# Reordered post-lookup step schedule of the DLRM tower, with coarser slicing of the low-part split on VectorE

A Trainium2 kernel in raw Bass, reviewed for correctness before it was run.

## The reference

~~~python
import numpy as np
import jax
import jax.numpy as jnp
def _softmax(x, axis=-1):
    return jax.nn.softmax(x, axis=axis)
def _gelu(x):
    return jax.nn.gelu(x, approximate=True)
def _silu(x):
    return jax.nn.silu(x)
def _sigmoid(x):
    return jax.nn.sigmoid(x)
def _layernorm(x, axis=-1, eps=1e-05):
    m = jnp.mean(x, axis=axis, keepdims=True)
    v = jnp.var(x, axis=axis, keepdims=True)
    return (x - m) / jnp.sqrt(v + eps)
def _scatter_add(tgt, idx, src, axis=0):
    return tgt.at[idx].add(src)
def _segment_sum(src, seg, n):
    return jax.ops.segment_sum(src, seg, n)
kernel_name = 'mk_dlrm_tower_d1_rec_r8_d3a3b1'
def setup_inputs(seed: int=0):
    np.random.seed(seed)
    _w = jnp.asarray
    def _rec_inputs():
        import jax
        import jax.numpy as jnp
        _tk = jax.random.key(seed)
        ids = jnp.stack([jax.random.randint(jax.random.fold_in(_tk, 200 + f), (512,), 0, v, jnp.int32) for f, v in enumerate([12500, 12500, 125000, 12500, 1000, 12500, 1000, 1250, 1250, 12500, 1250, 1000, 12500, 1000, 1250, 1250, 12500, 1000, 12500, 1250, 1000, 1250, 1250, 1250, 1250, 1000])], axis=1)
        tbl_0 = 0.05 * jax.random.normal(jax.random.fold_in(_tk, 500 + 0), (12500, 128), jnp.float32)
        tbl_1 = 0.05 * jax.random.normal(jax.random.fold_in(_tk, 500 + 1), (12500, 128), jnp.float32)
        tbl_2 = 0.05 * jax.random.normal(jax.random.fold_in(_tk, 500 + 2), (125000, 128), jnp.float32)
        tbl_3 = 0.05 * jax.random.normal(jax.random.fold_in(_tk, 500 + 3), (12500, 128), jnp.float32)
        tbl_4 = 0.05 * jax.random.normal(jax.random.fold_in(_tk, 500 + 4), (1000, 128), jnp.float32)
        tbl_5 = 0.05 * jax.random.normal(jax.random.fold_in(_tk, 500 + 5), (12500, 128), jnp.float32)
        tbl_6 = 0.05 * jax.random.normal(jax.random.fold_in(_tk, 500 + 6), (1000, 128), jnp.float32)
        tbl_7 = 0.05 * jax.random.normal(jax.random.fold_in(_tk, 500 + 7), (1250, 128), jnp.float32)
        tbl_8 = 0.05 * jax.random.normal(jax.random.fold_in(_tk, 500 + 8), (1250, 128), jnp.float32)
        tbl_9 = 0.05 * jax.random.normal(jax.random.fold_in(_tk, 500 + 9), (12500, 128), jnp.float32)
        tbl_10 = 0.05 * jax.random.normal(jax.random.fold_in(_tk, 500 + 10), (1250, 128), jnp.float32)
        tbl_11 = 0.05 * jax.random.normal(jax.random.fold_in(_tk, 500 + 11), (1000, 128), jnp.float32)
        tbl_12 = 0.05 * jax.random.normal(jax.random.fold_in(_tk, 500 + 12), (12500, 128), jnp.float32)
        tbl_13 = 0.05 * jax.random.normal(jax.random.fold_in(_tk, 500 + 13), (1000, 128), jnp.float32)
        tbl_14 = 0.05 * jax.random.normal(jax.random.fold_in(_tk, 500 + 14), (1250, 128), jnp.float32)
        tbl_15 = 0.05 * jax.random.normal(jax.random.fold_in(_tk, 500 + 15), (1250, 128), jnp.float32)
        tbl_16 = 0.05 * jax.random.normal(jax.random.fold_in(_tk, 500 + 16), (12500, 128), jnp.float32)
        tbl_17 = 0.05 * jax.random.normal(jax.random.fold_in(_tk, 500 + 17), (1000, 128), jnp.float32)
        tbl_18 = 0.05 * jax.random.normal(jax.random.fold_in(_tk, 500 + 18), (12500, 128), jnp.float32)
        tbl_19 = 0.05 * jax.random.normal(jax.random.fold_in(_tk, 500 + 19), (1250, 128), jnp.float32)
        tbl_20 = 0.05 * jax.random.normal(jax.random.fold_in(_tk, 500 + 20), (1000, 128), jnp.float32)
        tbl_21 = 0.05 * jax.random.normal(jax.random.fold_in(_tk, 500 + 21), (1250, 128), jnp.float32)
        tbl_22 = 0.05 * jax.random.normal(jax.random.fold_in(_tk, 500 + 22), (1250, 128), jnp.float32)
        tbl_23 = 0.05 * jax.random.normal(jax.random.fold_in(_tk, 500 + 23), (1250, 128), jnp.float32)
        tbl_24 = 0.05 * jax.random.normal(jax.random.fold_in(_tk, 500 + 24), (1250, 128), jnp.float32)
        tbl_25 = 0.05 * jax.random.normal(jax.random.fold_in(_tk, 500 + 25), (1000, 128), jnp.float32)
        _rk = jax.random.fold_in(_tk, 7)
        r_dense_features = -0.000292821 + 1.00034 * jax.random.normal(jax.random.fold_in(_rk, 101), (512, 128), jnp.float32)
        W_top1 = 0.0405887 * jax.random.normal(jax.random.fold_in(_tk, 801), (607, 512), jnp.float32)
        W_top2 = 0.0441942 * jax.random.normal(jax.random.fold_in(_tk, 802), (512, 256), jnp.float32)
        W_top3 = 0.0625 * jax.random.normal(jax.random.fold_in(_tk, 803), (256, 1), jnp.float32)
        b_top1 = jnp.zeros((512,), jnp.float32)
        b_top2 = jnp.zeros((256,), jnp.float32)
        return (r_dense_features, ids, tbl_0, tbl_1, tbl_2, tbl_3, tbl_4, tbl_5, tbl_6, tbl_7, tbl_8, tbl_9, tbl_10, tbl_11, tbl_12, tbl_13, tbl_14, tbl_15, tbl_16, tbl_17, tbl_18, tbl_19, tbl_20, tbl_21, tbl_22, tbl_23, tbl_24, tbl_25, W_top1, b_top1, W_top2, b_top2, W_top3)
    r_dense_features, ids, tbl_0, tbl_1, tbl_2, tbl_3, tbl_4, tbl_5, tbl_6, tbl_7, tbl_8, tbl_9, tbl_10, tbl_11, tbl_12, tbl_13, tbl_14, tbl_15, tbl_16, tbl_17, tbl_18, tbl_19, tbl_20, tbl_21, tbl_22, tbl_23, tbl_24, tbl_25, W_top1, b_top1, W_top2, b_top2, W_top3 = _rec_inputs()
    def _L0_rec_setup():
        import jax, jax.numpy as jnp
        import numpy as np
        F = 26
        _TRIU_I, _TRIU_J = np.triu_indices(F + 1, k=1)
        key = jax.random.key(seed)
        k1, k2 = jax.random.split(key)
        B, D = (4096, 128)
        dense_features = jax.random.normal(k1, (B, D), dtype=jnp.float32)
        sparse_features = jax.random.normal(k2, (B, F, D), dtype=jnp.float32)
        return {'dense_features': dense_features, 'sparse_features': sparse_features}
    _L0_rec_all = _L0_rec_setup()
    _L0_rec_in = {k: v for k, v in _L0_rec_all.items() if k in ()}
    del _L0_rec_all
    return {'r_dense_features': r_dense_features, 'ids': ids, 'tbl_0': tbl_0, 'tbl_1': tbl_1, 'tbl_2': tbl_2, 'tbl_3': tbl_3, 'tbl_4': tbl_4, 'tbl_5': tbl_5, 'tbl_6': tbl_6, 'tbl_7': tbl_7, 'tbl_8': tbl_8, 'tbl_9': tbl_9, 'tbl_10': tbl_10, 'tbl_11': tbl_11, 'tbl_12': tbl_12, 'tbl_13': tbl_13, 'tbl_14': tbl_14, 'tbl_15': tbl_15, 'tbl_16': tbl_16, 'tbl_17': tbl_17, 'tbl_18': tbl_18, 'tbl_19': tbl_19, 'tbl_20': tbl_20, 'tbl_21': tbl_21, 'tbl_22': tbl_22, 'tbl_23': tbl_23, 'tbl_24': tbl_24, 'tbl_25': tbl_25, 'W_top1': W_top1, 'b_top1': b_top1, 'W_top2': W_top2, 'b_top2': b_top2, 'W_top3': W_top3}
def reference(r_dense_features, ids, tbl_0, tbl_1, tbl_2, tbl_3, tbl_4, tbl_5, tbl_6, tbl_7, tbl_8, tbl_9, tbl_10, tbl_11, tbl_12, tbl_13, tbl_14, tbl_15, tbl_16, tbl_17, tbl_18, tbl_19, tbl_20, tbl_21, tbl_22, tbl_23, tbl_24, tbl_25, W_top1, b_top1, W_top2, b_top2, W_top3):
    import jax
    import jax.numpy as jnp
    def _L0_rec_ref(dense_features, sparse_features):
        import jax, jax.numpy as jnp
        import numpy as np
        F = 26
        _TRIU_I, _TRIU_J = np.triu_indices(F + 1, k=1)
        combined = jnp.concatenate([dense_features[:, None, :], sparse_features], axis=1)
        interactions = jnp.einsum('bfd,bgd->bfg', combined, combined)
        interactions_flat = interactions[:, _TRIU_I, _TRIU_J]
        return jnp.concatenate([dense_features, interactions_flat], axis=1)
    e = jnp.stack([tbl_0[ids[:, 0]], tbl_1[ids[:, 1]], tbl_2[ids[:, 2]], tbl_3[ids[:, 3]], tbl_4[ids[:, 4]], tbl_5[ids[:, 5]], tbl_6[ids[:, 6]], tbl_7[ids[:, 7]], tbl_8[ids[:, 8]], tbl_9[ids[:, 9]], tbl_10[ids[:, 10]], tbl_11[ids[:, 11]], tbl_12[ids[:, 12]], tbl_13[ids[:, 13]], tbl_14[ids[:, 14]], tbl_15[ids[:, 15]], tbl_16[ids[:, 16]], tbl_17[ids[:, 17]], tbl_18[ids[:, 18]], tbl_19[ids[:, 19]], tbl_20[ids[:, 20]], tbl_21[ids[:, 21]], tbl_22[ids[:, 22]], tbl_23[ids[:, 23]], tbl_24[ids[:, 24]], tbl_25[ids[:, 25]]], axis=1)
    z = _L0_rec_ref(r_dense_features, e)
    z = z.reshape(z.shape[0], -1)
    h = jnp.concatenate([z, r_dense_features], axis=1)
    h = jnp.maximum(h @ W_top1 + b_top1, 0.0)
    h = jnp.maximum(h @ W_top2 + b_top2, 0.0)
    y = h @ W_top3
    return y
_drawn_inputs = setup_inputs
def setup_inputs(seed=0):
    import zlib
    import numpy as np
    out = dict(_drawn_inputs(seed))
    spreads = {'b_top1': (0.0, 0.1), 'b_top2': (0.0, 0.1)}
    factors = {}
    for name, (base, spread) in spreads.items():
        noise = np.random.default_rng([zlib.crc32(name.encode()), seed]).standard_normal(out[name].shape)
        drawn = base * np.exp(spread * noise) if base else spread * noise
        out[name] = jnp.asarray(drawn.astype(out[name].dtype))
    for name, factor in factors.items():
        out[name] = (out[name] * factor).astype(out[name].dtype)
    return out
~~~

## The kernel before

This version passed the check below.

~~~python
import concourse.bass as bass
from concourse import mybir
from contextlib import ExitStack
N_TABLES = 26
NF = N_TABLES + 1
B, D = 512, 128
P = 128
TILES = B // P
H1, H2 = 512, 256
ROWS = [12500, 12500, 125000, 12500, 1000, 12500, 1000, 1250, 1250, 12500, 1250, 1000, 12500, 1000, 1250, 1250,
        12500, 1000, 12500, 1250, 1000, 1250, 1250, 1250, 1250, 1000]
SMALL = [4, 6, 11, 13, 17, 20, 25, 7, 8, 10]
GATHERED = [t for t in range(N_TABLES) if t not in SMALL]
TP_ROWS = 125
SPREAD = TP_ROWS // 16 * 16
MAX_CHUNKS = max(ROWS[t] for t in SMALL) // TP_ROWS
ORDER = [0] + [t + 1 for t in GATHERED] + [t + 1 for t in SMALL]
POS_GATHERED, POS_SMALL = 1, 1 + len(GATHERED)
GROUPS = [(t, f, min(f + 4, len(GATHERED))) for t in range(TILES) for f in range(0, len(GATHERED), 4)]
GROUPS_BEFORE = [sum(g[0] < t for g in GROUPS) for t in range(TILES + 1)]
DIAGS = (NF - 1) // 2
PAIRS = DIAGS * NF
CHUNKS = 3
CHUNK = PAIRS // CHUNKS
SQ = 32
SPAN = NF + DIAGS
def pair_rows():
    rows = []
    for d in range(1, DIAGS + 1):
        for f in range(NF):
            i, j = sorted((ORDER[f], ORDER[(f + d) % NF]))
            rows.append(D + i * NF - i * (i + 1) // 2 + (j - i - 1))
    return rows
def dlrm_tower(nc, ids, ids_small, dense, tables, w_dense, w_pairs, b1, w2, b2, w3, ident_src, rownum_src, out):
    fp32, fp32r, i16, i32, u32 = (mybir.dt.float32, mybir.dt.float32r, mybir.dt.int16, mybir.dt.int32,
                                  mybir.dt.uint32)
    ALU, ACT = mybir.AluOpType, mybir.ActivationFunctionType
    K = len(SMALL)
    NG = len(GATHERED)
    RAWS, SPLITS, HOTS, ACT_HOTS = 5, 3, 9, 3
    FIRST_PARTS = [(0, 2), (2, 4), (4, 8)]
    LOW_SLICES = 4
    WARM_UPS = 8
    WEIGHT_LOADS = 6
    ID_LOADS = [(0, 1), (1, 2), (2, 4), (4, 7), (7, K)]
    with ExitStack() as ctx:
        def sb(name, shape, dt=fp32):
            return ctx.enter_context(nc.sbuf_tensor(name, shape, dt))
        def ps(name, shape):
            return ctx.enter_context(nc.psum_tensor(name, shape, fp32))
        def sem(name):
            return ctx.enter_context(nc.semaphore(name))
        idx = sb("idx", [P, TILES, N_TABLES], i32)
        ident = sb("ident", [P, P])
        rownum = sb("rownum", [P, 2 * MAX_CHUNKS])
        ids_rep = sb("ids_rep", [P, K, B], i16)
        raw = sb("raw", [P, RAWS, MAX_CHUNKS * D])
        hi = sb("hi", [TP_ROWS, SPLITS, MAX_CHUNKS * D], fp32r)
        lo = sb("lo", [TP_ROWS, SPLITS, MAX_CHUNKS * D], fp32r)
        hot = sb("hot", [TP_ROWS, HOTS, B], fp32r)
        act_hot = sb("act_hot", [TP_ROWS, ACT_HOTS, B], fp32r)
        distance = sb("distance", [TP_ROWS, B])
        rows = sb("rows", [P, TILES, NG, D])
        dense_sb = sb("dense_sb", [P, TILES, D])
        dense_t = sb("dense_t", [D, B])
        feat = sb("feat", [D, B, NF])
        pairs = sb("pairs", [P, 2, CHUNKS, P])
        wds = sb("wds", [P, H1])
        b2_sb = sb("b2_sb", [P, H2 // P])
        w3_sb = sb("w3_sb", [P, H2 // P])
        y = sb("y", [1, B])
        warm = sb("warm", [P, 4 * P], mybir.dt.bfloat16)
        SLOT = (K - RAWS) % RAWS
        spent = raw[:, SLOT:SLOT + 2, :].rearrange("p s n -> p (s n)")
        wp = spent[0:CHUNK + 1, 0:CHUNKS * H1].rearrange("p (c n) -> p c n", c=CHUNKS)
        wd = spent[:, CHUNKS * H1:(CHUNKS + 2) * H1].rearrange("p (a n) -> p a n", a=2)
        w2_sb = raw[:, (SLOT + 2) % RAWS, 0:H1 // P * H2].rearrange("p (k n) -> p k n", k=H1 // P)
        h2 = raw[:, (SLOT + 2) % RAWS, H1 // P * H2:H1 // P * H2 + H2]
        gram_t = raw[:, (SLOT + 3) % RAWS, :]
        pairs_s = raw[:, (SLOT + 4) % RAWS, 0:2 * PAIRS].rearrange("p (a n) -> p a n", a=2)
        h1 = raw[:, (SLOT + 4) % RAWS, 2 * PAIRS:2 * PAIRS + H1]
        turn_ps = ps("turn_ps", [P, 2, 4 * P])
        gram_a = ps("gram_a", [P, SQ * SQ])
        gram_b = ps("gram_b", [P, SQ * SQ])
        mlp_ps = ps("mlp_ps", [P, 2, 4 * P])
        gram_ps = [gram_a, gram_b]
        idx_in = sem("idx_in")
        const_in = sem("const_in")
        dense_in = sem("dense_in")
        weights_in = sem("weights_in")
        rownum_in = sem("rownum_in")
        ids_in = [sem(f"ids_in{i}") for i in range(len(ID_LOADS))]
        low_in = sem("low_in")
        first_in = sem("first_in")
        part_in = [sem(f"part_in{i}") for i in range(len(FIRST_PARTS) + 2)]
        table_in = [sem(f"table_in{k}") for k in range(K)]
        rows_in = [sem(f"rows_in{n}") for n in range(len(GROUPS))]
        hi_done = sem("hi_done")
        lo_done = sem("lo_done")
        hot_done = sem("hot_done")
        hot_used = sem("hot_used")
        distance_done = sem("distance_done")
        act_hot_done = sem("act_hot_done")
        act_hot_used = sem("act_hot_used")
        look_out = sem("look_out")
        turn_done = sem("turn_done")
        turn_out = sem("turn_out")
        dense_out = sem("dense_out")
        warm_cleared = sem("warm_cleared")
        ones_done = sem("ones_done")
        wsum_done = sem("wsum_done")
        gram_done = sem("gram_done")
        gram_half = sem("gram_half")
        gram_out = sem("gram_out")
        picked = sem("picked")
        picked_act = sem("picked_act")
        chunk_out = sem("chunk_out")
        h1_act, h1_dve = sem("h1_act"), sem("h1_dve")
        h2_act, h2_dve = sem("h2_act"), sem("h2_dve")
        h1_done, h1_out = sem("h1_done"), sem("h1_out")
        h2_done, h2_out = sem("h2_done"), sem("h2_out")
        y_done, y_out = sem("y_done"), sem("y_out")
        stored = sem("stored")
        def chunks(k):
            return ROWS[SMALL[k]] // TP_ROWS
        def parts(k):
            if k == 0:
                return [(c0 * D, c1 * D) for c0, c1 in FIRST_PARTS]
            w = chunks(k) * D
            return [(0, w // 2), (w // 2, w)] if k == 1 else [(0, w)]
        def loads_of(k):
            return [i for i, (k0, k1) in enumerate(ID_LOADS) if k0 <= k < k1][0]
        LAST_PAIR = (K - 1) // 2
        def look_banks(pair):
            return gram_ps[(LAST_PAIR - pair + 1) % 2]
        LOOK_COPIES = LAST_PAIR + 2
        PARTS_BEFORE = [sum(len(parts(i)) for i in range(k)) for k in range(K + 1)]
        def row_column(k, c):
            return MAX_CHUNKS + c if chunks(k) == MAX_CHUNKS else c
        def skewed_gram(first, end):
            whole = gram_t[:, :]
            return bass.AP(whole.tensor, whole.offset + SQ + (SQ + 1) * first,
                           [whole.ap[0], [SQ, DIAGS], [SQ + 1, end - first]])
        def picked_pairs(t, first, end):
            return pairs_s[:, t % 2, :].rearrange("p (d f) -> p d f", f=NF)[:, :, first:end]
        ACT_CHUNKS = [2 if chunks(k) == MAX_CHUNKS and k % 2 else 1 for k in range(K)]
        HOTS_BEFORE = [sum(chunks(i) - ACT_CHUNKS[i] for i in range(k)) for k in range(K + 1)]
        ACT_HOTS_BEFORE = [sum(ACT_CHUNKS[:k]) for k in range(K + 1)]
        EARLY = [[], [], [0], [1], [], [2], [3], [4], [5], [6]]
        DENSE_AFTER = 1
        GRAM_PIECES = 8
        H1_PIECES = H1 // P
        last_t = TILES - 1
        group = sum(len(e) for e in EARLY)
        def rows_until(end):
            nonlocal group
            steps = [("rows", n) for n in range(group, end)]
            group = max(group, end)
            return steps
        def gram_pieces(t, first, end):
            return [("gram", (t, i)) for i in range(first, end)]
        def hidden1_pieces(t, first, end):
            return [("hidden1", (t, m)) for m in range(first, end)]
        STEPS = gram_pieces(0, 0, 1) + [("dense", 0)] + gram_pieces(0, 1, 3) + rows_until(8)
        STEPS += gram_pieces(0, 3, 4) + [("dense", 1)] + gram_pieces(0, 4, 6) + rows_until(9)
        STEPS += gram_pieces(0, 6, 8) + gram_pieces(1, 0, 2) + rows_until(10) + gram_pieces(1, 2, 3)
        STEPS += [("pairs", 0)] + hidden1_pieces(0, 0, 1) + gram_pieces(1, 3, 5) + hidden1_pieces(0, 1, 4)
        STEPS += rows_until(11) + gram_pieces(1, 5, 8) + rows_until(12) + [("hidden2", 0)] + gram_pieces(2, 0, 1)
        STEPS += [("pairs", 1)] + gram_pieces(2, 1, 3) + hidden1_pieces(1, 0, 3) + [("output", 0)]
        STEPS += gram_pieces(2, 3, 4) + hidden1_pieces(1, 3, 4) + gram_pieces(2, 4, 6) + rows_until(13)
        STEPS += [("hidden2", 1)] + gram_pieces(2, 6, 8) + rows_until(14) + [("dense", 2)] + rows_until(16)
        STEPS += [("output", 1), ("pairs", 2)] + gram_pieces(3, 0, 2) + [("last_dense", 3)] + gram_pieces(3, 2, 3)
        STEPS += hidden1_pieces(2, 0, 1) + gram_pieces(3, 3, 5) + hidden1_pieces(2, 1, 3) + [("pick", 3)]
        STEPS += hidden1_pieces(2, 3, 4) + gram_pieces(3, 5, 8)
        STEPS += [("hidden2", 2), ("pairs", 3), ("output", 2), ("finish", 3)]
        JOBS = []
        for k in range(K):
            JOBS += [("turn_dense", 0)] * (k == DENSE_AFTER) + [("rows", n) for n in EARLY[k]]
        JOBS += [step for step in STEPS if step[0] in ("rows", "pairs")]
        JOB = {job: i for i, job in enumerate(JOBS)}
        wide_ps = [mlp_ps[:, 1, 0:P], gram_a[:, 0:P], gram_a[:, 4 * P:5 * P],
                   turn_ps[:, (JOB["pairs", last_t] + 1) % 2, 0:P]]
        block = ctx.enter_context(nc.Block())
        @block.sync
        def _(sp):
            def load_ids(i):
                k0, k1 = ID_LOADS[i]
                row = ids_small[k0:k1, :].rearrange("(a k) b -> a (k b)", a=1)
                sp.dma_start(ids_rep[:, k0:k1, :].rearrange("p k b -> p (k b)"),
                             row.to_broadcast([P, (k1 - k0) * B])).then_inc(ids_in[i], 16)
            def source(k):
                return tables[SMALL[k]].rearrange("(p c) d -> p (c d)", c=chunks(k))
            def load_low(k):
                end = chunks(k) * D
                sp.dma_start(raw[SPREAD:TP_ROWS, k, 0:end], source(k)[SPREAD:TP_ROWS]).then_inc(first_in if k == 0 else low_in, 16)
            def load_part(k, i):
                w0, w1 = parts(k)[i]
                landed = first_in if (k, i) == (0, 0) else part_in[PARTS_BEFORE[k] + i]
                sp.dma_start(raw[0:SPREAD, k, w0:w1], source(k)[0:SPREAD, w0:w1]).then_inc(landed, 16)
            def load_table(k):
                end = chunks(k) * D
                sp.dma_start(raw[0:SPREAD, k % RAWS, 0:end], source(k)[0:SPREAD]).then_inc(table_in[k], 16)
                sp.dma_start(raw[SPREAD:TP_ROWS, k % RAWS, 0:end], source(k)[SPREAD:TP_ROWS]).then_inc(table_in[k], 16)
            sp.dma_start(idx[:], ids).then_inc(idx_in, 16)
            load_part(0, 0)
            load_low(0)
            load_part(0, 1)
            load_part(0, 2)
            load_ids(1)
            load_part(1, 0)
            load_low(1)
            load_part(1, 1)
            load_ids(2)
            load_table(2)
            sp.dma_start(ident[:], ident_src).then_inc(const_in, 16)
            sp.dma_start(dense_sb[:], dense.rearrange("(t p) d -> p t d", p=P)).then_inc(dense_in, 16)
            load_table(3)
            load_ids(3)
            load_table(4)
            load_ids(4)
            for k in range(RAWS, K):
                sp.wait_ge(lo_done, PARTS_BEFORE[k - RAWS + 1])
                load_table(k)
            sp.wait_ge(lo_done, PARTS_BEFORE[K - RAWS + 2])
            sp.dma_start(wp[0:CHUNK, :, :], w_pairs.rearrange("(c p) n -> p c n", p=CHUNK)).then_inc(weights_in, 16)
            sp.dma_start(wp[CHUNK:CHUNK + 1, 0, :], b1.rearrange("(a n) -> a n", a=1)).then_inc(weights_in, 16)
            sp.dma_start(wd[:], w_dense.rearrange("(a p) n -> p a n", p=P)).then_inc(weights_in, 16)
            sp.wait_ge(lo_done, PARTS_BEFORE[K - RAWS + 3])
            sp.dma_start(w2_sb[:], w2.rearrange("(k p) n -> p k n", p=P)).then_inc(weights_in, 16)
            sp.dma_start(b2_sb[:], b2.rearrange("(p k) -> p k", k=H2 // P)).then_inc(weights_in, 16)
            sp.dma_start(w3_sb[:], w3.rearrange("(p k) o -> p (k o)", k=H2 // P)).then_inc(weights_in, 16)
            sp.wait_ge(y_out, TILES)
            sp.dma_start(out.rearrange("b o -> o b"), y[:]).then_inc(stored, 16)
            sp.wait_ge(stored, 16)
        @block.gpsimd
        def _(pool):
            nc.gpsimd.memset(pairs[:], 1.0).then_inc(ones_done, 1)
            pool.wait_ge(idx_in, 16)
            for n, (t, f0, f1) in enumerate(GROUPS):
                for f in range(f0, f1):
                    tab = GATHERED[f]
                    nc.gpsimd.indirect_dma_start(
                        rows[:, t, f, :], None, tables[tab][:, :],
                        bass.IndirectOffsetOnAxis(ap=idx[:, t, tab:tab + 1].bitcast(u32), axis=0),
                    ).then_inc(rows_in[n], 16)
        @block.tensor
        def _(pe):
            def transpose_dense():
                job = JOB["turn_dense", 0]
                pe.wait_ge(const_in, 16)
                pe.wait_ge(dense_in, 16)
                if job >= 2:
                    pe.wait_ge(turn_out, job - 1)
                for t in range(TILES):
                    last = nc.tensor.transpose(turn_ps[:, job % 2, t * P:(t + 1) * P], dense_sb[:, t, :], ident[:])
                last.then_inc(turn_done, 1)
            def transpose_group(n):
                job = JOB["rows", n]
                t, f0, f1 = GROUPS[n]
                if n == 0:
                    pe.wait_ge(const_in, 16)
                pe.wait_ge(rows_in[n], 16 * (f1 - f0))
                if job >= 2:
                    pe.wait_ge(turn_out, job - 1)
                for f in range(f0, f1):
                    last = nc.tensor.transpose(turn_ps[:, job % 2, (f - f0) * P:(f - f0 + 1) * P],
                                               rows[:, t, f, :], ident[:])
                last.then_inc(turn_done, 1)
            def product(k, c, part, first, last):
                if c < chunks(k) - ACT_CHUNKS[k]:
                    n = HOTS_BEFORE[k] + c
                    pe.wait_ge(hot_done, n + 1)
                    one_hot, used = hot[0:TP_ROWS, n % HOTS, :], hot_used
                else:
                    n = ACT_HOTS_BEFORE[k] + c - (chunks(k) - ACT_CHUNKS[k])
                    pe.wait_ge(act_hot_done, n + 1)
                    one_hot, used = act_hot[:, n % ACT_HOTS, :], act_hot_used
                done = nc.tensor.matmul(look_banks(k // 2)[:, k % 2 * B:(k % 2 + 1) * B], part[:, k % SPLITS, c * D:(c + 1) * D],
                                        one_hot, start=first, stop=last)
                if part is lo:
                    done.then_inc(used, 1)
            def look_up(k):
                if k >= 4:
                    pe.wait_ge(look_out, k // 2 - 1)
                for i, (w0, w1) in enumerate(parts(k)):
                    cols = range(w0 // D, w1 // D)
                    if k == 0:
                        pe.wait_ge(hi_done, i + 1)
                        for c in cols:
                            product(k, c, hi, c == 0, False)
                        pe.wait_ge(lo_done, i + 1)
                        for c in cols:
                            product(k, c, lo, False, c == chunks(k) - 1)
                    else:
                        pe.wait_ge(lo_done, PARTS_BEFORE[k] + i + 1)
                        for c in cols:
                            product(k, c, hi, c == 0, False)
                            product(k, c, lo, False, c == chunks(k) - 1)
            def gram(t, piece):
                if piece == 0:
                    pe.wait_ge(turn_out, JOB["rows", GROUPS_BEFORE[t + 1] - 1] + 1)
                    pe.wait_ge(look_out, LOOK_COPIES - 1 if t == 0 else LOOK_COPIES)
                    if t >= 2:
                        pe.wait_ge(gram_out, t - 1)
                for s in range(piece * SQ // GRAM_PIECES, (piece + 1) * SQ // GRAM_PIECES):
                    for j in range(P // SQ):
                        b = t * P + j * SQ + s
                        last = nc.tensor.matmul(gram_ps[t % 2][j * SQ:j * SQ + NF, s * SQ:s * SQ + NF],
                                                feat[:, b, :], feat[:, b, :], start=True, stop=True)
                if piece == GRAM_PIECES - 1:
                    last.then_inc(gram_done, 1)
            def turn_pairs(t):
                job = JOB["pairs", t]
                pe.wait_ge(picked, t + 1)
                if t == last_t:
                    pe.wait_ge(picked_act, 1)
                pe.wait_ge(turn_out, job - 1)
                for c in range(CHUNKS):
                    last = nc.tensor.transpose(turn_ps[0:CHUNK, job % 2, c * P:(c + 1) * P],
                                               pairs_s[:, t % 2, c * CHUNK:(c + 1) * CHUNK], ident[:])
                last.then_inc(turn_done, 1)
            def dense(t):
                if t == 0:
                    pe.wait_ge(weights_in, 16 * WEIGHT_LOADS)
                    pe.wait_ge(wsum_done, 1)
                    pe.wait_ge(dense_out, 1)
                if t >= 2:
                    pe.wait_ge(y_out, t - 1)
                for m in range(H1_PIECES):
                    nc.tensor.matmul(mlp_ps[:, t % 2, m * P:(m + 1) * P], wds[:, m * P:(m + 1) * P],
                                     dense_t[:, t * P:(t + 1) * P], start=(m == 0), stop=False,
                                     skip_group_check=True)
            def hidden1(t, m):
                if m == 0:
                    pe.wait_ge(turn_out, JOB["pairs", t] + 1)
                o = mlp_ps[:, t % 2, m * P:(m + 1) * P]
                cols = slice(m * P, (m + 1) * P)
                for c in range(CHUNKS):
                    k = CHUNK + 1 if c == 0 else CHUNK
                    last = nc.tensor.matmul(o, wp[0:k, c, cols], pairs[0:k, t % 2, c, :], start=False,
                                            stop=(c == CHUNKS - 1), skip_group_check=True)
                if m == H1_PIECES - 1:
                    last.then_inc(h1_done, 1)
            def hidden2(t):
                pe.wait_ge(h1_out, t + 1)
                for m in range(H2 // P):
                    for k in range(H1 // P):
                        w = w2_sb[:, k, :].rearrange("p (q m) -> p m q", m=H2 // P)[:, m, :]
                        last = nc.tensor.matmul(mlp_ps[:, t % 2, m * P:(m + 1) * P], w, h1[:, k * P:(k + 1) * P],
                                                start=(k == 0), stop=(k == H1 // P - 1))
                last.then_inc(h2_done, 1)
            def finish(t):
                for c in range(CHUNKS):
                    pe.wait_ge(chunk_out, c + 1)
                    for m in range(H1_PIECES):
                        k = CHUNK + 1 if c == 0 else CHUNK
                        last = nc.tensor.matmul(wide_ps[m], wp[0:k, c, m * P:(m + 1) * P], pairs[0:k, t % 2, c, :],
                                                start=False, stop=(c == CHUNKS - 1))
                        if c == CHUNKS - 1:
                            last.then_inc(h1_done, 1)
                for k in range(H1_PIECES):
                    if k % 2 == 0:
                        pe.wait_ge(h1_dve, k // 2 + 1)
                    else:
                        pe.wait_ge(h1_act, k // 2 + 1)
                    for m in range(H2 // P):
                        w = w2_sb[:, k, :].rearrange("p (q m) -> p m q", m=H2 // P)[:, m, :]
                        last = nc.tensor.matmul(gram_b[:, m * 4 * P:m * 4 * P + P], w, h1[:, k * P:(k + 1) * P],
                                                start=(k == 0), stop=(k == H1_PIECES - 1))
                        if k == H1_PIECES - 1:
                            last.then_inc(h2_done, 1)
                pe.wait_ge(y_out, t)
                for k in range(H2 // P):
                    if k == 0:
                        pe.wait_ge(h2_act, 1)
                    else:
                        pe.wait_ge(h2_dve, 1)
                    last = nc.tensor.matmul(mlp_ps[0:1, 0, 0:P], w3_sb[:, k:k + 1], h2[:, k * P:(k + 1) * P],
                                            start=(k == 0), stop=(k == H2 // P - 1))
                last.then_inc(y_done, 1)
            def finish_dense(t, first, end):
                if first == 0:
                    pe.wait_ge(y_out, t - 1)
                    pe.wait_ge(gram_out, t)
                else:
                    pe.wait_ge(turn_out, JOB["pairs", t])
                for m in range(first, end):
                    nc.tensor.matmul(wide_ps[m], wds[:, m * P:(m + 1) * P], dense_t[:, t * P:(t + 1) * P],
                                     start=True, stop=False)
            def output(t):
                pe.wait_ge(h2_out, t + 1)
                for k in range(H2 // P):
                    last = nc.tensor.matmul(mlp_ps[0:1, t % 2, 0:P], w3_sb[:, k:k + 1], h2[:, k * P:(k + 1) * P],
                                            start=(k == 0), stop=(k == H2 // P - 1))
                last.then_inc(y_done, 1)
            pe.wait_ge(warm_cleared, 1)
            for i in range(WARM_UPS):
                nc.tensor.matmul(turn_ps[:, 0, :], warm[:, 0:P], warm[:], start=True, stop=True)
            for k in range(K):
                look_up(k)
                if k == DENSE_AFTER:
                    transpose_dense()
                for n in EARLY[k]:
                    transpose_group(n)
            for step, n in STEPS:
                if step == "rows":
                    transpose_group(n)
                elif step == "gram":
                    gram(*n)
                elif step == "hidden1":
                    hidden1(*n)
                elif step == "dense":
                    dense(n)
                elif step == "last_dense":
                    finish_dense(n, 0, H1_PIECES - 1)
                elif step == "pairs":
                    if n == last_t:
                        finish_dense(n, H1_PIECES - 1, H1_PIECES)
                    turn_pairs(n)
                elif step == "hidden2":
                    hidden2(n)
                elif step == "output":
                    output(n)
                elif step == "finish":
                    finish(n)
        @block.scalar
        def _(act):
            def copy_dense():
                job = JOB["turn_dense", 0]
                act.wait_ge(turn_done, job + 1)
                nc.scalar.copy(dense_t[:], turn_ps[:, job % 2, :]).then_inc(dense_out, 1)
                nc.scalar.copy(feat[:, :, 0], turn_ps[:, job % 2, :]).then_inc(turn_out, 1)
            def copy_group(n):
                job = JOB["rows", n]
                t, f0, f1 = GROUPS[n]
                act.wait_ge(turn_done, job + 1)
                nc.scalar.copy(feat[:, t * P:(t + 1) * P, POS_GATHERED + f0:POS_GATHERED + f1],
                               turn_ps[:, job % 2, 0:(f1 - f0) * P].rearrange("p (f b) -> p b f", f=f1 - f0),
                               ).then_inc(turn_out, 1)
            def split_high(k, first, end):
                if k >= SPLITS:
                    act.wait_ge(act_hot_used, ACT_HOTS_BEFORE[k - SPLITS + 1])
                for i in range(first, end):
                    w0, w1 = parts(k)[i]
                    if (k, i) == (0, 0):
                        act.wait_ge(first_in, 32)
                    elif k <= 1:
                        if (k, i) == (1, 0):
                            act.wait_ge(low_in, 16)
                        act.wait_ge(part_in[PARTS_BEFORE[k] + i], 16)
                    else:
                        act.wait_ge(table_in[k], 32)
                    nc.scalar.copy(hi[:, k % SPLITS, w0:w1], raw[0:TP_ROWS, k % RAWS, w0:w1]).then_inc(hi_done, 1)
            def act_one_hots(k):
                if k == 0:
                    act.wait_ge(rownum_in, 16)
                act.wait_ge(ids_in[loads_of(k)], 16)
                for i in range(ACT_CHUNKS[k]):
                    n = ACT_HOTS_BEFORE[k] + i
                    col = row_column(k, chunks(k) - ACT_CHUNKS[k] + i)
                    if n >= 1:
                        act.wait_ge(act_hot_done, n)
                    nc.scalar.activation(distance[:, :], ids_rep[0:TP_ROWS, k, :], ACT.Abs, scale=-1.0,
                                         bias=rownum[0:TP_ROWS, col:col + 1]).then_inc(distance_done, 1)
                    act.wait_ge(distance_done, n + 1)
                    if n >= ACT_HOTS:
                        act.wait_ge(act_hot_used, n - ACT_HOTS + 1)
                    nc.scalar.activation(act_hot[:, n % ACT_HOTS, :], distance[:, :], ACT.Relu, scale=-1.0,
                                         bias=1.0).then_inc(act_hot_done, 1)
            def copy_lookups(pair):
                k0, k1 = 2 * pair, min(2 * pair + 2, K)
                act.wait_ge(act_hot_used, ACT_HOTS_BEFORE[k1])
                found = look_banks(pair)[:, 0:(k1 - k0) * B].rearrange("p (k b) -> p b k", k=k1 - k0)
                for b0, b1 in [(0, P), (P, B)] if pair == LAST_PAIR else [(0, B)]:
                    nc.scalar.copy(feat[:, b0:b1, POS_SMALL + k0:POS_SMALL + k1], found[:, b0:b1, :]).then_inc(look_out, 1)
            def copy_pairs(t):
                job = JOB["pairs", t]
                act.wait_ge(turn_done, job + 1)
                if t == 0:
                    act.wait_ge(ones_done, 1)
                if t >= 2:
                    act.wait_ge(h1_done, t - 1)
                if t == last_t:
                    for c in range(CHUNKS):
                        nc.scalar.copy(pairs[0:CHUNK, t % 2, c, :],
                                       turn_ps[0:CHUNK, job % 2, c * P:(c + 1) * P]).then_inc(chunk_out, 1)
                    return
                nc.scalar.copy(pairs[0:CHUNK, t % 2, :, :],
                               turn_ps[0:CHUNK, job % 2, 0:CHUNKS * P].rearrange("p (c b) -> p c b", c=CHUNKS),
                               ).then_inc(turn_out, 1)
            def relu2(t):
                act.wait_ge(h2_done, t + 1)
                if t >= 1:
                    act.wait_ge(y_done, t)
                for m in range(H2 // P):
                    last = nc.scalar.activation(h2[:, m * P:(m + 1) * P], mlp_ps[:, t % 2, m * P:(m + 1) * P],
                                                ACT.Relu, bias=b2_sb[:, m:m + 1])
                last.then_inc(h2_out, 1)
            def pick_first(t):
                act.wait_ge(gram_half, t + 1)
                act.wait_ge(turn_done, JOB["pairs", t - 2] + 1)
                nc.scalar.copy(picked_pairs(t, 0, NF - DIAGS), skewed_gram(0, NF - DIAGS)).then_inc(picked_act, 1)
            def finish(t):
                act.wait_ge(h2_done, t)
                for m in (1, 3):
                    act.wait_ge(h1_done, t + m + 1)
                    nc.scalar.activation(h1[:, m * P:(m + 1) * P], wide_ps[m], ACT.Relu).then_inc(h1_act, 1)
                act.wait_ge(y_done, t)
                act.wait_ge(h2_done, t + 1)
                nc.scalar.activation(h2[:, 0:P], gram_b[:, 0:P], ACT.Relu, bias=b2_sb[:, 0:1]).then_inc(h2_act, 1)
                act.wait_ge(y_done, t + 1)
                nc.scalar.copy(y[0:1, t * P:(t + 1) * P], mlp_ps[0:1, 0, 0:P]).then_inc(y_out, 1)
            def copy_output(t):
                act.wait_ge(y_done, t + 1)
                nc.scalar.copy(y[0:1, t * P:(t + 1) * P], mlp_ps[0:1, t % 2, 0:P]).then_inc(y_out, 1)
            act.dma_start(rownum[:], rownum_src).then_inc(rownum_in, 16)
            act.dma_start(ids_rep[:, 0, :], ids_small[0:1, :].to_broadcast([P, B])).then_inc(ids_in[0], 16)
            split_high(0, 0, 2)
            act_one_hots(0)
            split_high(0, 2, 3)
            split_high(1, 0, 2)
            for k in range(K):
                if k + 1 < K:
                    act_one_hots(k + 1)
                if k + 2 < K:
                    split_high(k + 2, 0, 1)
                if k % 2 or k == K - 1:
                    copy_lookups(k // 2)
                if k == DENSE_AFTER:
                    copy_dense()
                for n in EARLY[k]:
                    copy_group(n)
            act.wait_ge(weights_in, 16 * WEIGHT_LOADS)
            for step, n in STEPS:
                if step == "rows":
                    copy_group(n)
                elif step == "pick":
                    pick_first(n)
                elif step == "pairs":
                    copy_pairs(n)
                elif step == "hidden2":
                    relu2(n)
                elif step == "output":
                    copy_output(n)
                elif step == "finish":
                    finish(n)
        @block.vector
        def _(dve):
            def split_low(k, first, end):
                for i in range(first, end):
                    w0, w1 = parts(k)[i]
                    dve.wait_ge(hi_done, PARTS_BEFORE[k] + i + 1)
                    nc.vector.tensor_tensor(lo[:, k % SPLITS, w0:w1], raw[0:TP_ROWS, k % RAWS, w0:w1],
                                            hi[:, k % SPLITS, w0:w1].bitcast(fp32),
                                            ALU.subtract).then_inc(lo_done, 1)
            def split_low_slice(k, i):
                w0, w1 = (chunks(k) * D * i // LOW_SLICES, chunks(k) * D * (i + 1) // LOW_SLICES)
                if i == 0:
                    dve.wait_ge(hi_done, PARTS_BEFORE[k + 1])
                last = nc.vector.tensor_tensor(lo[:, k % SPLITS, w0:w1], raw[0:TP_ROWS, k % RAWS, w0:w1],
                                               hi[:, k % SPLITS, w0:w1].bitcast(fp32), ALU.subtract)
                if i == LOW_SLICES - 1:
                    last.then_inc(lo_done, 1)
            def one_hots(k, c0, c1):
                if k == 0:
                    dve.wait_ge(rownum_in, 16)
                dve.wait_ge(ids_in[loads_of(k)], 16)
                for c in range(c0, c1):
                    n = HOTS_BEFORE[k] + c
                    if n >= HOTS:
                        dve.wait_ge(hot_used, n - HOTS + 1)
                    col = row_column(k, c)
                    nc.vector.tensor_scalar(hot[0:TP_ROWS, n % HOTS, :], ids_rep[0:TP_ROWS, k, :],
                                            rownum[0:TP_ROWS, col:col + 1], None, ALU.is_equal).then_inc(hot_done, 1)
            def turn_gram(t):
                dve.wait_ge(gram_done, t + 1)
                if t >= 1:
                    dve.wait_ge(picked, t)
                src = gram_ps[t % 2][:, :].rearrange("p (s g) -> p g s", g=SQ)
                dst = gram_t[:, :].rearrange("p (g f) -> p g f", f=SQ)
                nc.vector.transpose(dst[:, 0:NF, :], src[:, 0:NF, :]).then_inc(gram_half, 1)
                nc.vector.transpose(dst[:, NF:SPAN, :], src[:, 0:DIAGS, :]).then_inc(gram_out, 1)
                dve.wait_ge(gram_out, t + 1)
                if t >= 2:
                    dve.wait_ge(turn_done, JOB["pairs", t - 2] + 1)
                first = NF - DIAGS if t == last_t else 0
                nc.vector.tensor_copy(picked_pairs(t, first, NF), skewed_gram(first, NF)).then_inc(picked, 1)
            def relu1(t):
                dve.wait_ge(h1_done, t + 1)
                if t >= 1:
                    dve.wait_ge(h2_done, t)
                nc.vector.tensor_scalar(h1[:], mlp_ps[:, t % 2, :], 0.0, None, ALU.max).then_inc(h1_out, 1)
            def finish(t):
                dve.wait_ge(h2_done, t)
                for m in (0, 2):
                    dve.wait_ge(h1_done, t + m + 1)
                    nc.vector.tensor_scalar(h1[:, m * P:(m + 1) * P], wide_ps[m], 0.0, None,
                                            ALU.max).then_inc(h1_dve, 1)
                dve.wait_ge(y_done, t)
                dve.wait_ge(h2_done, t + 2)
                nc.vector.tensor_scalar(h2[:, P:2 * P], gram_b[:, 4 * P:5 * P], b2_sb[:, 1:2], 0.0,
                                        ALU.add, ALU.max).then_inc(h2_dve, 1)
            nc.vector.memset(warm[:].bitcast(u32), 0).then_inc(warm_cleared, 1)
            for i, (c0, c1) in enumerate(FIRST_PARTS):
                one_hots(0, c0, min(c1, chunks(0) - ACT_CHUNKS[0]))
                split_low(0, i, i + 1)
            split_low(1, 0, len(parts(1)))
            one_hots(1, 0, chunks(1) - ACT_CHUNKS[1])
            split_low(2, 0, 1)
            for k in range(2, K):
                n = chunks(k) - ACT_CHUNKS[k]
                for i in range(LOW_SLICES):
                    one_hots(k, n * i // LOW_SLICES, n * (i + 1) // LOW_SLICES)
                    if k + 1 < K:
                        split_low_slice(k + 1, i)
            dve.wait_ge(weights_in, 16 * WEIGHT_LOADS)
            nc.vector.tensor_tensor(wds[:], wd[:, 0, :], wd[:, 1, :], ALU.add).then_inc(wsum_done, 1)
            for step, n in STEPS:
                if step == "gram" and n[1] == GRAM_PIECES - 1:
                    turn_gram(n[0])
                elif step == "hidden1" and n[1] == H1_PIECES - 1:
                    relu1(n[0])
                elif step == "finish":
                    finish(n)
def kernel(**inputs):
    import numpy as np
    import concourse.bacc as bacc
    from concourse.bass_utils import run_bass_kernel_spmd
    nc = bacc.Bacc("TRN2", target_bir_lowering=False, num_devices=1)
    arrays = {}
    def give(name, a):
        name = "in_" + name
        a = np.ascontiguousarray(a)
        arrays[name] = a
        return nc.dram_tensor(name, a.shape, mybir.dt.from_np(a.dtype), kind="ExternalInput").ap()
    w1 = np.asarray(inputs["W_top1"])
    ids = np.asarray(inputs["ids"])
    n_pairs = CHUNKS * CHUNK
    rownum = np.concatenate([np.arange(P)[:, None] * c + np.arange(MAX_CHUNKS)[None, :] for c in (8, 10)], 1)
    args = [
        give("ids", ids.reshape(TILES, P, N_TABLES).transpose(1, 0, 2)),
        give("ids_small", np.ascontiguousarray(ids.T[SMALL]).view(np.int16)[:, ::2]),
        give("dense", inputs["r_dense_features"]),
        [give(f"tbl_{t}", inputs[f"tbl_{t}"]) for t in range(N_TABLES)],
        give("w_dense", np.concatenate([w1[0:D], w1[D + n_pairs:]], 0)),
        give("w_pairs", w1[pair_rows()]),
        give("b1", inputs["b_top1"]),
        give("w2", inputs["W_top2"]),
        give("b2", inputs["b_top2"]),
        give("w3", inputs["W_top3"]),
        give("ident", np.eye(P, dtype=np.float32)),
        give("rownum", rownum.astype(np.float32)),
    ]
    out = nc.dram_tensor("out_0", (B, 1), mybir.dt.float32, kind="ExternalOutput").ap()
    dlrm_tower(nc, *args, out)
    return run_bass_kernel_spmd(nc, [arrays], core_ids=[0]).results[0]["out_0"]
~~~

## The change

The change rearranges `STEPS`, the one list that TensorE, ScalarE and VectorE all walk after the lookups. Transposes of gathered rows, Gram pieces and MLP pieces of different tiles then fill each other's waits better. Tile 0's pairs are turned earlier, and the dense part of each tile is placed in a gap where TensorE would otherwise stall. `LOW_SLICES` falls from 4 to 2, so VectorE issues fewer, larger subtracts between its one-hot comparisons.

~~~diff
--- before.py
+++ after.py
@@ -38,9 +38,9 @@
     K = len(SMALL)
     NG = len(GATHERED)
     RAWS, SPLITS, HOTS, ACT_HOTS = 5, 3, 9, 3
     FIRST_PARTS = [(0, 2), (2, 4), (4, 8)]
-    LOW_SLICES = 4
+    LOW_SLICES = 2
     WARM_UPS = 8
     WEIGHT_LOADS = 6
     ID_LOADS = [(0, 1), (1, 2), (2, 4), (4, 7), (7, K)]
     with ExitStack() as ctx:
@@ -160,19 +160,19 @@
         def gram_pieces(t, first, end):
             return [("gram", (t, i)) for i in range(first, end)]
         def hidden1_pieces(t, first, end):
             return [("hidden1", (t, m)) for m in range(first, end)]
-        STEPS = gram_pieces(0, 0, 1) + [("dense", 0)] + gram_pieces(0, 1, 3) + rows_until(8)
-        STEPS += gram_pieces(0, 3, 4) + [("dense", 1)] + gram_pieces(0, 4, 6) + rows_until(9)
-        STEPS += gram_pieces(0, 6, 8) + gram_pieces(1, 0, 2) + rows_until(10) + gram_pieces(1, 2, 3)
-        STEPS += [("pairs", 0)] + hidden1_pieces(0, 0, 1) + gram_pieces(1, 3, 5) + hidden1_pieces(0, 1, 4)
-        STEPS += rows_until(11) + gram_pieces(1, 5, 8) + rows_until(12) + [("hidden2", 0)] + gram_pieces(2, 0, 1)
-        STEPS += [("pairs", 1)] + gram_pieces(2, 1, 3) + hidden1_pieces(1, 0, 3) + [("output", 0)]
-        STEPS += gram_pieces(2, 3, 4) + hidden1_pieces(1, 3, 4) + gram_pieces(2, 4, 6) + rows_until(13)
-        STEPS += [("hidden2", 1)] + gram_pieces(2, 6, 8) + rows_until(14) + [("dense", 2)] + rows_until(16)
-        STEPS += [("output", 1), ("pairs", 2)] + gram_pieces(3, 0, 2) + [("last_dense", 3)] + gram_pieces(3, 2, 3)
-        STEPS += hidden1_pieces(2, 0, 1) + gram_pieces(3, 3, 5) + hidden1_pieces(2, 1, 3) + [("pick", 3)]
-        STEPS += hidden1_pieces(2, 3, 4) + gram_pieces(3, 5, 8)
+        STEPS = gram_pieces(0, 0, 2) + [("dense", 0)] + gram_pieces(0, 2, 8) + rows_until(8)
+        STEPS += gram_pieces(1, 0, 1) + [("pairs", 0)] + rows_until(9) + gram_pieces(1, 1, 2) + rows_until(10)
+        STEPS += gram_pieces(1, 2, 3) + hidden1_pieces(0, 0, 1) + rows_until(11) + gram_pieces(1, 3, 4)
+        STEPS += hidden1_pieces(0, 1, 4) + gram_pieces(1, 4, 6) + [("dense", 1)] + gram_pieces(1, 6, 8)
+        STEPS += rows_until(12) + [("hidden2", 0)] + gram_pieces(2, 0, 1) + [("pairs", 1)] + rows_until(13)
+        STEPS += hidden1_pieces(1, 0, 1) + gram_pieces(2, 1, 2) + hidden1_pieces(1, 1, 2) + gram_pieces(2, 2, 3)
+        STEPS += hidden1_pieces(1, 2, 3) + [("output", 0)] + rows_until(14) + gram_pieces(2, 3, 7)
+        STEPS += hidden1_pieces(1, 3, 4) + gram_pieces(2, 7, 8) + [("hidden2", 1), ("output", 1), ("pairs", 2)]
+        STEPS += rows_until(15) + [("last_dense", 3)] + hidden1_pieces(2, 0, 1) + rows_until(16)
+        STEPS += hidden1_pieces(2, 1, 2) + gram_pieces(3, 0, 5) + [("pick", 3), ("dense", 2)]
+        STEPS += hidden1_pieces(2, 2, 4) + gram_pieces(3, 5, 8)
         STEPS += [("hidden2", 2), ("pairs", 3), ("output", 2), ("finish", 3)]
         JOBS = []
         for k in range(K):
             JOBS += [("turn_dense", 0)] * (k == DENSE_AFTER) + [("rows", n) for n in EARLY[k]]
~~~

## The check

The check is the build for the chip, then a run in the instruction-level simulator with its race detector on. The run must end, and the outputs must be finite and agree with the reference within bounds. The ways it can end:

A. it passes
B. a data race: two accesses to the same memory (SBUF, PSUM or DRAM) that nothing orders, a PSUM bank conflict among them
C. a semaphore race: a wait that different increments can meet, or an increment or clear that is not ordered with a wait and can change what the wait sees
D. deadlock or hang: instructions wait on each other for ever, whether the build finds the cycle, the simulator stops, or the run times out
E. NaN or inf turns up in an output or on the way
F. wrong values: finite, but they differ from the reference by more than the check allows
G. a read of memory that was never written or still holds another tile's data, or an access out of bounds
H. the build refuses the kernel: no space, an operand or instruction that the hardware rules do not allow, or a check of the builder such as low-precision accumulation
I. the chip stops the program with an error

## The review, before the run

**Schedule as expanded.** Groups 0–6 are transposed early, so `rows_until(8)` starts at group 7. The jobs become turn_dense 0, rows 0–6 = 1–7, rows 7 = 8, pairs 0 = 9, rows 8–11 = 10–13, pairs 1 = 14, rows 12–13 = 15–16, pairs 2 = 17, rows 14–15 = 18–19, pairs 3 = 20. TensorE and ScalarE both take this order from `STEPS`, so `turn_done` and `turn_out` count the same jobs.

**mlp_ps, the riskiest buffer.** `dense(t)` opens the hidden-1 sum with `start=(m == 0), stop=False`. `hidden1(t, m)` adds the pairs and the bias row with `start=False`. Nothing but program order on TensorE puts `dense(t)` before `hidden1(t, 0)`.
- Tile 0: dense 0 follows gram(0,1), and hidden1(0,0) comes much later. Safe.
- Tile 1: dense 1 follows gram(1,5), and hidden1(1,0) comes after pairs 1. Safe.
- Tile 2: the list reads `[("last_dense", 3)] + hidden1_pieces(2, 0, 1) + rows_until(16)`, then `hidden1_pieces(2, 1, 2) + gram_pieces(3, 0, 5) + [("pick", 3), ("dense", 2)]`. Pieces 0 and 1 of hidden1(2) run before dense 2.

The `last_dense` step is for tile 3 and writes `wide_ps`, so it does not stand in for dense 2.

In bank 0, hidden1(2,0) and hidden1(2,1) add or overwrite onto what hidden2(0), output(0) and the older sums left. Then dense 2 with m=0 has start set. By the Trainium skill's PSUM page, such a matmul overwrites its own columns and clears the written bits of the whole 2 KiB bank. Piece 0 is replaced by the dense product. Piece 1, with `start=False`, meets clear bits and is overwritten as well. Pieces 2 and 3 get their pairs afterwards and are right.

For batch rows 256–383, hidden units 0–255 therefore lose every interaction term and `b_top1`.

**Size of the error.**
- Dense·embedding products have a spread of about 0.05·√128 ≈ 0.57. Twenty-six of them times 0.0406 give about 0.12.
- The bias spread is 0.1, so about 0.155 is missing from a pre-activation of spread about 0.68.
- Carried through W_top2 and W_top3 this is roughly 0.05 on y, whose spread is about 0.34, over 128 of the 512 rows. That is far above fp32 rounding and finite.

**Does anything stop earlier?**
- Race on bank 0: `finish_dense(3, 0, 3)` does `pe.wait_ge(y_out, t - 1)`, that is ≥ 2, before hidden1(2,0). copy_output(0) has already left the bank, even though dense 2's own wait comes late.
- Group check: `dense` and `hidden1` both pass `skip_group_check=True`. Tile 3's open groups are in mlp bank 1, gram_a and, from pairs 3 on, turn bank 1, and no other start touches these before `finish`.
- gram_a for `wide_ps[1:3]`: `gram_out ≥ 3` covers turn_gram(2). gram(3) writes gram_b after `gram_out ≥ 2`.
- `wide_ps[3]` is turn bank (20+1)%2 = 1. Its last user is job 19, and `turn_out ≥ 20` is awaited.
- pairs buffer: copy_pairs(2) waits `h1_done ≥ 1` and copy_pairs(3) waits `≥ 2`.
- pairs_s waits on `turn_done` of tile t−2.
- h1 and h2 reuse is held by `h2_done` and `y_done`.

**Deadlock.** VectorE's order is turn_gram 0, relu1 0, turn_gram 1, relu1 1, turn_gram 2, relu1 2, turn_gram 3, finish. ScalarE blocks at pick 3 on `gram_half ≥ 4`. TensorE needs nothing new from ScalarE through gram(3,7), and relu1(2) needs only `h1_done ≥ 3` and `h2_done ≥ 2`. pairs 0–3 each follow a complete gram of their tile. No cycle was found.

**LOW_SLICES = 2.** Both the `n * i // LOW_SLICES` ranges and the column ranges cover everything. `lo_done` still rises once per table from k=2 on. one_hots(k) needs hots of table k−1 or before to be used. The nine slots do not close a cycle.

**Uninitialised reads, bounds, dtypes.** Views, shapes and DMAs are unchanged, and bank 0 was fully written by tile 0 before hidden1(2,0) touches it.

**Least trust:** the position of `("dense", 2)` after two hidden1 pieces of tile 2.

Chances: A 2%, B 2%, C 1%, D 1%, E 0.5%, F 91%, G 0.5%, H 1.5%, I 0.5%.

Forecast: F

## The result

The version gave wrong values.

~~~text
output 0 (512, 1): relative error 1.055e-01 (under 2e-2 is asked for); farthest at (258, 0): -0.09649670124053955 for 0.06157243251800537
~~~

## Why

**The fault.** These lines of the new `STEPS` put the dense part of tile 2 behind the first two pair pieces of the same tile:

`STEPS += rows_until(15) + [("last_dense", 3)] + hidden1_pieces(2, 0, 1) + rows_until(16)`
`STEPS += hidden1_pieces(2, 1, 2) + gram_pieces(3, 0, 5) + [("pick", 3), ("dense", 2)]`

TensorE walks `STEPS` in order, so it runs `hidden1(2, 0)`, `hidden1(2, 1)`, `dense(2)`, `hidden1(2, 2)`, `hidden1(2, 3)`. All five write bank 0 of `mlp_ps`, since `t % 2` is 0.

`hidden1` does not open the sum: its matmuls carry `start=False`. `dense` opens the sum with `start=(m == 0), stop=False`. By the Trainium skill's PSUM page, the matmul that opens a group clears the written bits of its whole bank on the quadrants it writes, and a later matmul without that flag overwrites where the bit is clear.

- m=0 of `dense(2)` overwrites columns 0–127, so the pair sums of piece 0 are gone.
- m=1 meets cleared bits in columns 128–255 and overwrites them, so piece 1 is gone.
- m=2 and m=3 overwrite old contents, and the last two `hidden1` pieces then add to them correctly.

For batch rows 256–383, hidden units 0–255 thus hold only the dense product. The interaction terms are missing, and so is `b_top1`, which enters as the extra row of chunk 0. `relu1(2)` then reads a bank that is finite and fully written.

The version before ran `dense` 2 ahead of `hidden1_pieces(2, 0, 1)`. Its pass also supports the bank-wide clear in the simulator. There `dense(2)` wrote m=1 to 3 with `start=False` onto columns that still held old sums, and the result was right.

**The message.** The farthest row, 258, is row 2 of tile 2. The lost terms have a spread of about 0.155 in half the hidden units, which makes roughly 0.05 on y against a spread of about 0.34. If the printed figure is a ratio of norms over the output, a quarter of the rows wrong by that much gives near 0.08, close to the measured 1.055e-01. The error of about 0.158 at row 258 is a plausible largest case among 128 rows.

No wait guards this order. It is a matter of one engine's program order, and both functions pass `skip_group_check=True`.

**Repair.** No repaired version was run. A small repair moves the step ahead of the first pair piece:

`STEPS += rows_until(15) + [("dense", 2), ("last_dense", 3)] + hidden1_pieces(2, 0, 1) + rows_until(16)`

`("dense", 2)` is then dropped from behind `("pick", 3)`. This restores the missing order, so by reading it cures the fault. `dense(2)` waits for `y_out` of 1, and `output(0)` already stands earlier. `JOBS` takes just the rows and pairs steps from `STEPS`, and ScalarE and VectorE ignore the dense steps, so job numbers and the other engines stay as they are.

`LOW_SLICES = 2` has nothing to do with it: the two slices still cover every column and chunk. By reading, the other moved steps keep dense before `hidden1` for tiles 0 and 1, and `last_dense` before `finish` for tile 3.

**Not settled.** The tool prints one row and one relative error. It does not show that only rows 256–383 are wrong, nor that the repaired order passes.

## On a chip

Yes, the chip would give wrong numbers too, with no error: the Trainium skill's PSUM page reports as measured on trn2 that an opening matmul clears the bits of its whole bank on the quadrants it writes, so later matmuls overwrite the partial sums there. The order itself is fixed by TensorE's program order in the code; the kernel was not shown running on a chip.

## The review in hindsight

The review was right, and the deciding step was to list, tile by tile, where `dense(t)` stands against `hidden1(t, 0)`: "Nothing but program order on TensorE puts `dense(t)` before `hidden1(t, 0)`." It then found "Pieces 0 and 1 of hidden1(2) run before dense 2".

Two further checks kept this from being a guess. It noted that `last_dense` belongs to tile 3 and writes `wide_ps`, so it cannot stand in for `dense` 2. It also followed the bank-wide clear to show that piece 1 is lost as well, although its dense matmul has `start=False`.

To choose between letters, it checked that `last_dense` waits for `y_out` of 2 before `hidden1(2, 0)` writes bank 0, which removes the race with the copy of `output(0)`. It also estimated the error: about 0.05 on y, whose spread is about 0.34, over 128 rows, far above fp32 rounding. The run reports row 258, inside the named tile, and a relative error of 1.055e-01, which fits. No flaw that bears on the forecast shows.

## What to carry to other kernels

When a change reorders a hand-written schedule, list for every PSUM accumulation group the step that opens it and the steps that add to it, tile by tile, and check that the opener comes first. Here all the steps run on one engine and no semaphore guarded their order; with the group check disabled, it was the comparison with the reference that caught the fault. An opener that arrives late also discards partial sums in other columns of its bank, on the quadrants it writes, when later matmuls without the flag write there.
